# A change to a kernel

A Trainium2 kernel in raw Bass. Each change is traced through the code before it is run; then its result is given, and at the end why.

## The inputs

From the reference program:

~~~python
kernel_name = 'mk_vit_tower_d1_tok_img768_r4_ecd18a'
~~~

The reference program's inputs, by name, type and shape:

~~~text
x: float32 [2, 32, 128, 128]
L0_tok_conv_w: float32 [128, 32, 8, 8]
L0_tok_conv_b: float32 [128]
L0_tok_ln1_g: float32 [2, 128]
L0_tok_ln1_b: float32 [2, 128]
L0_tok_qkv_w: float32 [2, 128, 1536]
L0_tok_out_w: float32 [2, 512, 128]
L0_tok_out_b: float32 [2, 128]
L0_tok_ln2_g: float32 [2, 128]
L0_tok_ln2_b: float32 [2, 128]
L0_tok_ff1_w: float32 [2, 128, 512]
L0_tok_ff1_b: float32 [2, 512]
L0_tok_ff2_w: float32 [2, 512, 128]
L0_tok_ff2_b: float32 [2, 128]
L0_tok_lnf_g: float32 [128]
L0_tok_lnf_b: float32 [128]
L0_tok_head_w: float32 [128, 192]
L0_tok_head_b: float32 [192]
L0_attn_W_qkv: float32 [192, 576]
L0_attn_W_out: float32 [192, 192]
L0_attn_b_out: float32 [192]
L0_ffn_w_fc: float32 [768, 192]
L0_ffn_b_fc: float32 [768]
L0_ffn_w_proj: float32 [192, 768]
L0_ffn_b_proj: float32 [192]
L0_ffn_alpha_e: float32 [3]
L0_ffn_alpha_r: float32 [3]
~~~

## The kernel

This version passes the check below. Parts that the changes do not touch are left out, as marked.

~~~python
from contextlib import ExitStack
import numpy as np
import concourse.bass as bass
from concourse import mybir
F32 = mybir.dt.float32
F32R = mybir.dt.float32r
U8 = mybir.dt.uint8
ALU = mybir.AluOpType
ACT = mybir.ActivationFunctionType
AX_X = mybir.AxisListType.X
P = 128
IMAGES, LAYERS = 2, 2
CHANNELS, SIDE, PATCH = 32, 128, 8
TOKENS = (SIDE // PATCH) ** 2
TILES = TOKENS // P
# ... lines 16 to 36 left out
STEPS = IMAGES * LAYERS
# ... lines 38 to 59 left out
def build(nc, small, embed0, patches1, qkv_w, rest_w, rows, mix, fc_w, proj_w, head_w, aqkv_w, aout_w, out):
    with ExitStack() as ctx:
# ... lines 62 to 94 left out
        projw_raw = sb("projw_raw", [P, HC, E])
# ... lines 96 to 168 left out
        loaded = {n: sem(f"loaded_{n}") for n in (
            ["small", "mix", "rows", "fc", "proj", "head", "aqkv", "aout", "qkv1"]
# ... lines 171 to 175 left out
        mixing = sem("mixing")
        split_hi, split_lo = ({n: sem(f"{n}_{part}") for n in ("qkv0_q", "qkv0_k", "qkv0_v", "qkv1", "ff1_0", "ff1_1", "aqkv", "fc")}
                              for part in ("hi", "lo"))
        fc_mixed = sem("fc_mixed")
        mixed_weights = sem("mixed_weights")
        conv_done = sem("conv_done")
        x_ready = sems("x_ready")
        moments, rstd_ready, xn_ready, turned, tile0_ready, tile1_ready, norm_ready, yT_lo_ready = (
            sems(n) for n in ("moments", "rstd_ready", "xn_ready", "turned", "tile0_ready", "tile1_ready",
                              "norm_ready", "yT_lo_ready"))
# ... lines 186 to 210 left out
        cw3_done, cw3_ready, qz3_turned, qzT3_ready, out3_done, fc_done, hid3_ready, proj_done = (
            sem(n) for n in ("cw3_done", "cw3_ready", "qz3_turned", "qzT3_ready", "out3_done", "fc_done",
                             "hid3_ready", "proj_done"))
        def LN1(l):
            return 2 * l
        def LN2(l):
            return 2 * l + 1
        LNF, LN3, LN4 = 2 * LAYERS, 2 * LAYERS + 1, 2 * LAYERS + 2
        TURNED = {LNF: 3 * LAYERS + 1, LN3: 3 * LAYERS + 3, LN4: 3 * LAYERS + 5}
        TURNED.update({LN1(l): 3 * l + 2 for l in range(LAYERS)})
        TURNED.update({LN2(l): 3 * l + 3 for l in range(LAYERS)})
        LOW = {LN3: 2 * LAYERS + 1, LN4: 2 * LAYERS + 2}
        LOW.update({n: n + 1 for n in range(2 * LAYERS)})
# ... lines 224 to 230 left out
        def _(sp):
# ... lines 232 to 251 left out
            sp.dma_start(qkvw[1][:], qkv_w[1]).then_inc(loaded["qkv1"], 16)
# ... lines 253 to 266 left out
        def _(pe):
# ... lines 268 to 296 left out
            def turn_norm1(i, l, banks):
                for t in range(TILES):
                    pe.wait_ge(xn_ready[i], XN[LN1(l)] + t + 1)
# ... lines 300 to 371 left out
            def ff1_begin(l, i):
                pe.wait_ge(split_lo[f"ff1_{l}"], 1)
# ... lines 374 to 379 left out
            def ff1_end(l, i):
                pe.wait_ge(yT_lo_ready[i], LOW[LN2(l)])
# ... lines 382 to 425 left out
            def wait_norm3_low(i, n):
                pe.wait_ge(yT_lo_ready[i], LOW[n])
            def qk3(i):
                pe.wait_ge(split_lo["aqkv"], EPC)
# ... lines 430 to 463 left out
                mm.then_inc(qz3_turned, 1)
            def attend3(i):
                pe.wait_ge(cw3_ready, i + 1)
                pe.wait_ge(qzT3_ready, i + 1)
                for t in range(TILES):
                    for c in range(ECH):
                        mm = nc.tensor.matmul(VB[1][:, t * E:(t + 1) * E], qzT3[i][:, c, t * P:(t + 1) * P],
                                              cw3[i][:, c, :], start=(c == 0), stop=(c == ECH - 1))
                mm.then_inc(out3_done, 1)
            def fc3_part(i, hc, which):
                return product3(FB[i][hc // 2][:, (hc % 2) * TOKENS:(hc % 2 + 1) * TOKENS], i, which, slice(0, TOKENS),
                                fcw_parts, slice(hc * P, (hc + 1) * P), True)
            def fc3_chunk(i, hc):
                fc3_part(i, hc, "high")
                return fc3_part(i, hc, "low")
            def proj3(i, c, tiles=range(TILES)):
                pe.wait_ge(hid3_ready, HC * i + c + 1)
                for t in tiles:
                    mm = nc.tensor.matmul(QB[t][:, 0:E], hid3[i][:, c, t * P:(t + 1) * P],
                                          projw[:, c, :], start=(c == 0), stop=(c == HC - 1))
                    if c == HC - 1:
                        mm.then_inc(proj_done, 1)
            def values(l, i, t, which):
                if which == "high" and l == 0:
                    pe.wait_ge(split_hi["qkv0_v"], 1)
                elif l == 0:
                    pe.wait_ge(split_lo["qkv0_v"], 1)
                return v_part(l, i, t, which)
            warm_up(CB)
            conv(0)
            conv(1, 0, 6)
            pe.wait_ge(loaded["small"], 16)
            turn_norm1(0, 0, VB)
            conv(1, 6, 9)
            pe.wait_ge(tile0_ready[0], 1)
            pe.wait_ge(tile1_ready[0], 1)
            pe.wait_ge(split_hi["qkv0_k"], 1)
            k_part(0, 0, 2, "high")
            k_part(0, 0, 0, "high")
            conv(1, 9, 10, (1,))
            pe.wait_ge(split_lo["qkv0_k"], 1)
            k_part(0, 0, 2, "weight_low")
            k_part(0, 0, 0, "weight_low")
            pe.wait_ge(yT_lo_ready[0], LOW[LN1(0)])
            k_part(0, 0, 2, "low")
            k_chunk(0, 0, 3).then_inc(k_done[0], 1)
            k_part(0, 0, 0, "low")
            k_chunk(0, 0, 1).then_inc(k_done[0], 1)
            pe.wait_ge(split_hi["qkv0_q"], 1)
            q_part(0, 0, 0, "high")
            values(0, 0, 1, "high")
            pe.wait_ge(split_lo["qkv0_q"], 1)
            q_part(0, 0, 0, "weight_low")
            q_part(0, 0, 0, "low").then_inc(q_done[0], 1)
            q_part(0, 0, 1, "high")
            q_part(0, 0, 1, "weight_low")
            q_part(0, 0, 1, "low").then_inc(q_done[0], 1)
            v_part(0, 0, 0, "high")
            conv(1, 10, 11, (1,))
            values(0, 0, 0, "weight_low")
            conv(1, 9, 10, (0,))
            v_part(0, 0, 0, "low").then_inc(v_done[0], 1)
            conv(1, 10, 11, (0,))
            turn_k(0, 0, 0)
            turn_k(0, 0, 1)
            v_part(0, 0, 1, "weight_low")
            v_part(0, 0, 1, "low").then_inc(v_done[0], 1)
            conv(1, 11, 13)
            for t in range(TILES):
                context(0, 0, t)
            for t in range(TILES):
                conv(1, 13, KCONV, (t,))
            turn_q(0, 0, 0)
            pe.wait_ge(x_ready[1], TILES)
            context_out(0, 0)
            turn_q(0, 0, 1)
            attend(0, 0, 0)
            turn_norm1(1, 0, HALVES)
            attend(0, 0, 1)
            for s in range(1, STEPS):
# ... lines 544 to 555 stand in the diff
                k_part(l, i, 2, "low")
                k_chunk(l, i, 3).then_inc(k_done[i], 1)
                k_part(l, i, 0, "low")
                k_part(l, i, 1, "high")
                k_part(l, i, 1, "weight_low")
# ... lines 561 to 566 stand in the diff
                q_part(l, i, 1, "weight_low")
                v_part(l, i, 0, "high")
                q_part(l, i, 1, "low").then_inc(q_done[i], 1)
                v_part(l, i, 0, "weight_low")
                turn_norm(ip, LN2(lp), SB_)
                v_part(l, i, 0, "low").then_inc(v_done[i], 1)
                v_part(l, i, 1, "weight_low")
                turn_k(l, i, 0)
                ff1_begin(lp, ip)
                turn_k(l, i, 1)
                v_part(l, i, 1, "low").then_inc(v_done[i], 1)
                ff1_end(lp, ip)
                for t in range(TILES):
                    context(l, i, t)
                ff2(lp, ip, FF2)
                turn_q(l, i, 0)
                context_out(l, i)
                turn_q(l, i, 1)
                attend(l, i, 0)
                if s < STEPS - 1:
                    turn_norm1(1 - i, (s + 1) // 2, HALVES)
                    attend(l, i, 1)
            attend(1, 1, 1)
            turn_norm(0, LNF, CB)
            offset_through_head()
            head(0)
            turn_norm(1, LN2(1), QB[0])
            ff1_begin(1, 1)
            ff1_end(1, 1)
            turn_norm3(0, LN3, T3)
            ff2(1, 1, FF2_LAST)
            pe.wait_ge(split_lo["aqkv"], EPC)
            pe.wait_ge(end_zeroed, 2)
            wait_norm3(0, LN3)
            qk3_part(0, 0, "high")
            qk3_part(0, 1, "high")
            wait_norm3_low(0, LN3)
            qk3_part(0, 0, "low").then_inc(qk3_done, 1)
            pe.wait_ge(x_new[1], TILES * LAYERS)
            v3_part(0, 0, "high")
            qk3_part(0, 1, "low").then_inc(qk3_done, 1)
            turn_norm(1, LNF, CB)
            v3_part(0, 0, "low").then_inc(v3_done, 1)
            v3_part(0, 1, "high")
            head(1)
            v3_part(0, 1, "low").then_inc(v3_done, 1)
            k3_over_tokens(0)
            context3(0)
            context_out3(0)
            turn_q3(0)
            turn_norm3(1, LN3, T3)
            attend3(0)
            wait_norm3(1, LN3)
            wait_norm3_low(1, LN3)
            for t in range(TILES):
                qk3_part(1, t, "high")
                qk3_part(1, t, "low").then_inc(qk3_done, 1)
            v3_part(1, 0, "high")
            v3_part(1, 0, "low").then_inc(v3_done, 1)
            pe.wait_ge(h2_ready[0], 1)
            v3_part(1, 1, "high")
            turn_norm3(0, LN4, T4)
            v3_part(1, 1, "low").then_inc(v3_done, 1)
            k3_over_tokens(1)
            context3(1)
            pe.wait_ge(split_lo["fc"], EPC)
            wait_norm3(0, LN4)
            wait_norm3_low(0, LN4)
            fc3_chunk(0, 2)
            fc3_chunk(0, 0)
            fc3_part(0, 1, "high")
            context_out3(1)
            fc3_part(0, 3, "high")
            turn_q3(1)
            fc3_part(0, 1, "low").then_inc(fc_done, 1)
            fc3_part(0, 3, "low").then_inc(fc_done, 1)
            fc3_chunk(0, 4)
            attend3(1)
            pe.wait_ge(mixed_weights, 1)
            proj3(0, 0)
# ... lines 647 to 671 left out
        def _(dve):
            def add_moments(i, n, src, t, width, ready, count):
                dve.wait_ge(ready, count)
                if n in (LN1(0), LN3):
# ... lines 676 to 685 left out
            def norm_apply(i, n, src, width):
                dve.wait_ge(rstd_ready[i], n + 1)
                for t in range(TILES):
                    nc.vector.tensor_scalar(xn[i][:, t, 0:width], src[:, t, 0:width], mv[i][:, t, 0:1],
                                            rstd[i][:, t:t + 1], ALU.subtract, ALU.mult).then_inc(xn_ready[i], 1)
# ... lines 691 to 700 left out
            def norm1_tile0(i, l, bankof):
                g, b = col("ln1_g", l), col("ln1_b", l)
                dve.wait_ge(turned[i], TURNED[LN1(l)] - 1)
                nc.vector.tensor_scalar(yT_hi[i][:, 0:P], bankof[:, 0:P], g, b, ALU.mult, ALU.add).then_inc(tile0_ready[i], 1)
                nc.vector.tensor_scalar(yT[i][:, 0:P], bankof[:, 0:P], g, b, ALU.mult, ALU.add).then_inc(tile0_ready[i], 1)
            def norm1_low(i, l):
                dve.wait_ge(tile0_ready[i], 2 * l + 2)
                dve.wait_ge(tile1_ready[i], 2 * l + 2)
                nc.vector.tensor_tensor(yT_lo[i][:], yT[i][:], yT_hi[i][:].bitcast(F32),
                                        ALU.subtract).then_inc(yT_lo_ready[i], 1)
            def norm2_low(i, l):
                dve.wait_ge(norm_ready[i], 2 * l + 2)
                nc.vector.tensor_tensor(yT_lo[i][:], yT[i][:], yT_hi[i][:].bitcast(F32),
                                        ALU.subtract).then_inc(yT_lo_ready[i], 1)
# ... lines 715 to 718 left out
            def norm3_low(i, n, c, bankof):
# ... lines 720 to 722 left out
                else:
                    nc.vector.tensor_tensor(yT3_end[i][REST:P, :], bankof[0:REST, 0:TOKENS],
                                            yT3_end[i][0:REST, :].bitcast(F32), ALU.subtract).then_inc(yT_lo_ready[i], 1)
            def weight_low_part(name, n, raw, hi, lo):
                dve.wait_ge(split_hi[name], n)
                nc.vector.tensor_tensor(lo, raw, hi.bitcast(F32), ALU.subtract).then_inc(split_lo[name], 1)
# ... lines 729 to 732 left out
            def mix_alpha():
# ... lines 734 to 736 left out
                nc.vector.tensor_tensor(alpha[:].rearrange("p (i j) -> p i j", i=len(EMBED)),
                                        e.unsqueeze(2).to_broadcast(shape), r.unsqueeze(1).to_broadcast(shape),
                                        ALU.mult).then_inc(mixing, 1)
            def mix_masks():
                dve.wait_ge(mixing, 1)
                dve.wait_ge(loaded["mix"], 16)
                nc.vector.tensor_tensor(weighted[:], mix_sb[:], alpha[:].unsqueeze(1).to_broadcast([P, NMIX, MIX]),
                                        ALU.mult).then_inc(mixing, 1)
            def mix_sum():
                dve.wait_ge(mixing, 2)
                nc.vector.tensor_reduce(coef[:], weighted[:], AX_X, ALU.add).then_inc(mixing, 1)
# ... lines 748 to 772 left out
            def v_to_sbuf(l, i, t):
                dve.wait_ge(v_done[i], TILES * l + t + 1)
                nc.vector.tensor_scalar(vtok[i][:, t, :], VB[t][:], DH ** -0.5, None, ALU.mult).then_inc(vtok_odd_ready[i], 1)
# ... lines 776 to 786 left out
            def context_scaled(l, i, c):
                dve.wait_ge(cw_done[i], l + 1)
                dve.wait_ge(rksum_ready[i], l + 1)
                nc.vector.tensor_scalar(cw[i][:, c, :], WB[c % 2][:, (c // 2) * D:(c // 2 + 1) * D], rksum[i][:, c:c + 1],
                                        None, ALU.mult).then_inc(cw1_ready[i], 1)
# ... lines 792 to 801 left out
            def h_from_head(i, t):
# ... lines 803 to 805 left out
                nc.vector.scalar_tensor_tensor(out=h[i][:, t, :], in0=HB[i][:, t * E:(t + 1) * E], scalar=rstd[i][:, t:t + 1],
                                               in1=headb[:], op0=ALU.mult, op1=ALU.add).then_inc(h_ready[i], 1)
# ... lines 808 to 815 left out
            def q3_times_k_sum(i):
                dve.wait_ge(ksum3_done, i + 1)
                nc.vector.scalar_tensor_tensor(out=qks3[i], in0=KB[1][:, 0:E].unsqueeze(1).to_broadcast([P, TILES, E]),
                                               scalar=1.0, in1=qk3[i][:, :, 0:E], op0=ALU.add,
                                               op1=ALU.mult).then_inc(z3_chain, 1)
# ... lines 821 to 831 left out
            def z3_apply(i):
                dve.wait_ge(z3_chain, 4 * i + 4)
                nc.vector.tensor_tensor(qz3[i].rearrange("p t (h d) -> p t h d", d=D3), qk3_q(i),
                                        z3[i][:].unsqueeze(3).to_broadcast([P, TILES, H3, D3]), ALU.mult).then_inc(qz3_ready, 1)
            def qk3_q(i):
                return qk3[i][:, :, 0:E].rearrange("p t (h d) -> p t h d", d=D3)
            def kv3_masked(i):
                dve.wait_ge(kv3_done, i + 1)
                nc.vector.tensor_tensor(kv3[i][:], KB[0][0:EC, 0:ECH * EC].rearrange("p (c e) -> p c e", c=ECH),
                                        headmask.unsqueeze(1).to_broadcast([EC, ECH, EC]),
                                        ALU.mult).then_inc(kv3_ready, 1)
# ... lines 843 to 871 left out
            norm_stats(0, LN1(0), x[0], D, x_ready[0], 1, 1)
            norm_apply(0, LN1(0), x[0], D)
# ... lines 874 to 877 left out
            for s in range(STEPS):
# ... lines 879 to 882 left out
                if s:
                    norm_apply(ip, LN2(lp), x[ip], D)
# ... lines 885 to 889 left out
                if s:
# ... lines 891 to 899 left out
                    for t in range(TILES):
                        add_ff(lp, ip, t, FF2)
                        add_moments(ip, LN1(lp + 1), x[ip], t, D, x_new[ip], TILES * lp + t + 1)
                    for t in range(TILES):
                        close_moments(ip, LN1(lp + 1), t, D, t + 1)
                else:
# ... lines 906 to 916 left out
                    norm_stats(1, LN1(0), x[1], D, x_ready[1], 1, 1)
                    mix_masks()
                context_scaled(l, i, 1)
                if s < STEPS - 1:
                    norm_apply(1 - i, LN1((s + 1) // 2), x[1 - i], D)
# ... lines 922 to 926 left out
                if s < STEPS - 1:
                    norm1_tile0(1 - i, (s + 1) // 2, SB_)
                    norm1_low(1 - i, (s + 1) // 2)
                add_moments(i, LN2(l), x[i], 0, D, x_mid[i], TILES * l + 1)
                add_attention(l, i, 1)
                close_moments(i, LN2(l), 0, D, 1)
                add_moments(i, LN2(l), x[i], 1, D, x_mid[i], TILES * l + 2)
                close_moments(i, LN2(l), 1, D, 3)
            norm_apply(1, LN2(1), x[1], D)
# ... lines 936 to 939 left out
            norm2_low(1, 1)
# ... lines 941 to 984 left out
            k3_guard(1)
            z3_from_denominator(1)
            z3_apply(1)
            q3_to_sbuf(1)
            add_attention3(1)
            norm_stats(1, LN4, h[1], E, h2_ready[1], 1, 0)
            norm_apply(1, LN4, h[1], E)
            norm3_high(1, LN4, 0, T4[0])
            for c in range(EPC):
                norm3_low(1, LN4, c, T4[c])
            add_ff3(0)
            add_ff3(1)
        @block.scalar
        def _(act):
            def load_table(func):
                nc.scalar.activation(table_in[:], minus_half[:], func).then_inc(table_loaded, 1)
            def norm1_tile1(i, l, bankof):
                g, b = col("ln1_g", l), col("ln1_b", l)
                at = slice(P, 2 * P)
                act.wait_ge(turned[i], TURNED[LN1(l)])
                nc.scalar.activation(yT_hi[i][:, at], bankof[:, at], ACT.Identity, bias=b, scale=g).then_inc(tile1_ready[i], 1)
                nc.scalar.activation(yT[i][:, at], bankof[:, at], ACT.Identity, bias=b, scale=g).then_inc(tile1_ready[i], 1)
            def norm2_high(i, l, bankof):
                act.wait_ge(turned[i], TURNED[LN2(l)])
                nc.scalar.activation(yT_hi[i][:], bankof[:, 0:TOKENS], ACT.Identity, bias=col("ln2_b", l),
                                     scale=col("ln2_g", l)).then_inc(norm_ready[i], 1)
            def norm2_full(i, l, bankof):
                act.wait_ge(turned[i], TURNED[LN2(l)])
                nc.scalar.activation(yT[i][:], bankof[:, 0:TOKENS], ACT.Identity, bias=col("ln2_b", l),
                                     scale=col("ln2_g", l)).then_inc(norm_ready[i], 1)
            def normf(i, bankof):
                act.wait_ge(turned[i], TURNED[LNF])
                nc.scalar.activation(yT[i][:], bankof[:, 0:TOKENS], ACT.Copy, scale=col("lnf_g")).then_inc(norm_ready[i], 1)
            def norm3_high(i, n, c, bankof):
                act.wait_ge(turned[i], TURNED[n] - EPC + c + 1)
                rows = (P, REST)[c]
                nc.scalar.activation((yT3_hi, yT3_end)[c][i][0:rows, :], bankof[0:rows, 0:TOKENS],
                                     ACT.Copy).then_inc(hi3_ready[c], 1)
            def q3_to_sbuf(i):
                act.wait_ge(qz3_turned, i + 1)
                nc.scalar.activation(qzT3[i][:].rearrange("p c t -> p (c t)"),
                                     QB[0][0:EC, 0:ECH * TOKENS], ACT.Copy).then_inc(qzT3_ready, 1)
            def weight_high_part(name, raw, hi):
                nc.scalar.activation(hi, raw, ACT.Copy).then_inc(split_hi[name], 1)
            def k_exp(l, i):
                for c in (2, 3, 0, 1):
                    act.wait_ge(nkmax_ready[i], 2 * l + 2 - c // 2)
                    nc.scalar.activation(kexp[i][:, c, :], KB[c // 2][:, (c % 2) * TOKENS:(c % 2 + 1) * TOKENS],
                                         ACT.Exp, bias=nkmax[i][:, c:c + 1],
                                         accum_out=ksum[i][:, c:c + 1]).then_inc(kexp_ready[i], 1)
            def q_exp(l, i, t):
                act.wait_ge(qsub_ready, TILES * step(l, i) + t + 1)
                nc.scalar.activation(q[i][:, t, :], q[i][:, t, :], ACT.Exp).then_inc(qexp_ready, 1)
            def v_to_sbuf(l, i, t):
                act.wait_ge(v_done[i], TILES * l + t + 1)
                nc.scalar.activation(vtok[i][:, t, :], VB[t][:], ACT.Copy, scale=DH ** -0.5).then_inc(vtok_even_ready[i], 1)
            def context_scaled(l, i, c):
                act.wait_ge(cw_done[i], l + 1)
                act.wait_ge(rksum_ready[i], l + 1)
                if c == 3:
                    act.wait_ge(cw1_ready[i], l + 1)
                nc.scalar.activation(cw[i][:, c, :], WB[c % 2][:, (c // 2) * D:(c // 2 + 1) * D], ACT.Copy,
                                     scale=rksum[i][:, c:c + 1]).then_inc(cw_ready[i], 1)
            def q_to_sbuf(l, i, t):
                act.wait_ge(q_turned[i], TILES * l + t + 1)
                nc.scalar.activation(qT[i][:, t, :], QB[t][:], ACT.Copy).then_inc(qT_ready[i], 1)
            def gelu(l, i):
                for c in range(FC):
                    act.wait_ge(ff1_done[i], 2 * l + c // 2 + 1)
                    src = (SB_ if c < 2 else CB)
                    nc.scalar.activation(hid[i][:, c, :], src[:, (c % 2) * TOKENS:(c % 2 + 1) * TOKENS], ACT.Gelu,
                                         bias=col("ff1_b", l * FC + c)).then_inc(hid_ready[i], 1)
            def phi3_exp(i, t):
                act.wait_ge(qk3m_ready, TILES * i + t + 1)
                nc.scalar.activation(qk3e[i][:, t, :], qk3m[i][:, t, :], ACT.Exp).then_inc(qk3e_ready, 1)
            def v3_to_sbuf(i, t):
                act.wait_ge(v3_done, TILES * i + t + 1)
                nc.scalar.activation(v3[i][:, t, :], VB[t][:, 0:E], ACT.Copy).then_inc(v3_ready, 1)
            def context3_to_sbuf(i):
                act.wait_ge(cw3_done, i + 1)
                nc.scalar.activation(cw3[i][:].rearrange("p c e -> p (c e)"), VB[0][0:EC, 0:ECH * E],
                                     ACT.Copy).then_inc(cw3_ready, 1)
            def gelu3(i):
                act.wait_ge(mixing, 4)
                for hc in range(HC):
                    act.wait_ge(fc_done, HC // 2 * i + hc // 2 + 1)
                    src = FB[i][hc // 2]
                    nc.scalar.activation(hid3[i][:, hc, :], src[:, (hc % 2) * TOKENS:(hc % 2 + 1) * TOKENS],
                                         ACT.Gelu_apprx_tanh, bias=fcb[:, hc:hc + 1]).then_inc(hid3_ready, 1)
            def qkv1_high_part(third):
                at = slice(third * INNER, (third + 1) * INNER)
                weight_high_part("qkv1", qkvw[1][:, at], qkvw_parts[1][0][:, at])
            def fc_high_part(c):
                act.wait_ge(fc_mixed, c + 1)
                weight_high_part("fc", fcw[:, c, :], fcw_parts[0][:, c, :])
            act.wait_ge(consts_set, 2)
            load_table(ACT.Exp)
            for n in "kqv":
                act.wait_ge(loaded[f"qkv0_{n}"], 16)
                weight_high_part(f"qkv0_{n}", qkvw[0][:, THIRDS[n]], qkvw_parts[0][0][:, THIRDS[n]])
                if n == "k":
                    norm1_tile1(0, 0, VB[1])
            for s in range(STEPS):
                l, i = divmod(s, IMAGES)
                lp, ip = divmod(s - 1, IMAGES)
                k_exp(l, i)
                if s == 0:
                    act.wait_ge(loaded["rest0"], 16)
                    weight_high_part("ff1_0", ff1w_all(0), ff1w_parts[0][0][:])
                if s:
                    norm2_high(ip, lp, SB_)
                    norm2_full(ip, lp, SB_)
                if s:
                    v_to_sbuf(l, i, 0)
                    for t in range(TILES):
                        q_exp(l, i, t)
                    gelu(lp, ip)
                else:
                    q_exp(l, i, 0)
                    v_to_sbuf(l, i, 0)
                    q_exp(l, i, 1)
# ... lines 1106 to 1117 stand in the diff
                q_to_sbuf(l, i, 1)
                if s < STEPS - 1:
                    norm1_tile1(1 - i, (s + 1) // 2, CB)
                if s == 0:
                    qkv1_high_part(0)
                    qkv1_high_part(2)
                elif s < STEPS - 1:
                    load_table(ACT.Exp)
            normf(0, CB)
            norm2_high(1, 1, QB[0])
            norm2_full(1, 1, QB[0])
            gelu(1, 1)
            load_table(ACT.Exp)
# ... lines 1131 to 1142 stand in the diff
            v3_to_sbuf(1, 0)
            norm3_high(0, LN4, 1, T4[1])
            load_table(ACT.Gelu_apprx_tanh)
            context3_to_sbuf(1)
            gelu3(0)
            norm3_high(1, LN4, 1, T4[1])
            gelu3(1)
        @block.gpsimd
        def _(pool):
            def rsqrt(i, n):
                pool.wait_ge(moments[i], 2 * TILES * (n + 1))
                nc.gpsimd.tensor_tensor(rstd[i][:], mv[i][:, :, 1], minus_half[:], ALU.pow).then_inc(rstd_ready[i], 1)
            def after_norm(i, n):
                pool.wait_ge(xn_ready[i], XN[n] + TILES)
            def norm2_low(i, l):
                pool.wait_ge(norm_ready[i], 2 * l + 2)
                nc.gpsimd.tensor_tensor(yT_lo[i][:], yT[i][:], yT_hi[i][:].bitcast(F32),
                                        ALU.subtract).then_inc(yT_lo_ready[i], 1)
            def add_bias(i, name, l, ready, count):
                pool.wait_ge(loaded["rows"], 16)
                pool.wait_ge(ready, count)
                at = ROW[name] + l * D
                nc.gpsimd.tensor_tensor(xb[i][:], x[i][:], rows_sb[:, at:at + D].unsqueeze(1).to_broadcast([P, TILES, D]),
                                        ALU.add).then_inc(xb_ready[i], 1)
            def normalise_q(l, i, t):
                pool.wait_ge(rqsum_ready, TILES * step(l, i) + t + 1)
                nc.gpsimd.tensor_tensor(qn[i][:, t, :].rearrange("p (h d) -> p h d", h=HEADS),
                                        q[i][:, t, :].rearrange("p (h d) -> p h d", h=HEADS),
                                        rqsum[i][:, t, :].unsqueeze(2).to_broadcast([P, HEADS, DH]),
                                        ALU.mult).then_inc(qn_ready[i], 1)
            def add_bias3(i, row, ready, count):
                pool.wait_ge(ready, count)
                nc.gpsimd.tensor_tensor(hb[i][:], h[i][:], row.unsqueeze(1).to_broadcast([P, TILES, E]),
                                        ALU.add).then_inc(hb_ready[i], 1)
            def mix_fc_bias():
                pool.wait_ge(mixing, 3)
                b_fc = small_sb[:, P + EC + COL["b_fc"][0]:P + EC + COL["b_fc"][0] + HC]
                nc.gpsimd.tensor_tensor(fcb[:], proj_mix[:, :, ESEG], b_fc, ALU.mult).then_inc(mixing, 1)
            def mix_proj_bias():
                pool.wait_ge(mixing, 3)
                pool.wait_ge(loaded["rows"], 16)
                b_proj = rows_sb[:, ROW["b_proj"]:ROW["b_proj"] + E].rearrange("p (s n) -> p s n", n=SEG)
                nc.gpsimd.tensor_tensor(projb[:].rearrange("p (s n) -> p s n", n=SEG), b_proj,
                                        bias_mix.unsqueeze(2).to_broadcast([P, ESEG, SEG]),
                                        ALU.mult).then_inc(mixed_weights, 1)
            def mix_fc(c):
                pool.wait_ge(mixing, 3)
                pool.wait_ge(loaded["fc"], 16)
                view = fcw[:, c, :].rearrange("p (s n) -> p s n", n=SEG)
                nc.gpsimd.tensor_tensor(view, view, fc_mix[:, c, :].unsqueeze(2).to_broadcast([P, HSEG, SEG]),
                                        ALU.mult).then_inc(fc_mixed, 1)
            def mix_proj(c):
                pool.wait_ge(mixing, 3)
                pool.wait_ge(loaded["proj"], 16)
                view = projw[:, c, :].rearrange("p (s n) -> p s n", n=SEG)
                part = nc.gpsimd.tensor_tensor(view, view, proj_mix[:, c, 0:ESEG].unsqueeze(2).to_broadcast([P, ESEG, SEG]),
                                               ALU.mult)
                if c == HC - 1:
                    part.then_inc(mixed_weights, 1)
            def weight_low_part(name, n, raw, hi, lo):
                pool.wait_ge(split_hi[name], n)
                nc.gpsimd.tensor_tensor(lo, raw, hi.bitcast(F32), ALU.subtract).then_inc(split_lo[name], 1)
            def third(w, n):
                at = (1, 0, 2)[n] * INNER
                return w[:, at:at + INNER]
            def qkv1_low_part(n):
                weight_low_part("qkv1", n + 1, third(qkvw[1], n), third(qkvw_parts[1][0], n), third(qkvw_parts[1][1], n))
            def aqkv_low_part(c):
                rows = slice(0, (P, REST)[c])
                weight_low_part("aqkv", 1, aqkvw[rows, c, :], aqkvw_parts[0][rows, c, :], aqkvw_parts[1][rows, c, :])
            def fc_low_part(c):
                rows = slice(0, (P, REST)[c])
                weight_low_part("fc", c + 1, fcw[rows, c, :], fcw_parts[0][rows, c, :], fcw_parts[1][rows, c, :])
            b_out = rows_sb[:, ROW["b_out"]:ROW["b_out"] + E]
            pool.wait_ge(loaded["small"], 16)
            pool.wait_ge(consts_set, 2)
            rsqrt(0, LN1(0))
            after_norm(0, LN1(0))
            pool.wait_ge(yT_lo_ready[0], LOW[LN1(0)])
            for n in "qv":
                weight_low_part(f"qkv0_{n}", 1, qkvw[0][:, THIRDS[n]], qkvw_parts[0][0][:, THIRDS[n]],
                                qkvw_parts[0][1][:, THIRDS[n]])
            def next_rsqrt(i, n):
                rsqrt(i, n)
                after_norm(i, n)
            add_bias(0, "out_b", 0, x_ready[0], TILES)
            weight_low_part("ff1_0", 1, ff1w_all(0), ff1w_parts[0][0][:], ff1w_parts[0][1][:])
            for t in range(TILES):
# ... lines 1231 to 1240 stand in the diff
            normalise_q(0, 1, 0)
            add_bias(1, "out_b", 0, x_ready[1], TILES)
# ... lines 1243 to 1284 stand in the diff
            add_bias3(1, projb[:], h2_ready[1], 1)
def _chunks(w, rows):
    return np.ascontiguousarray(w.reshape(w.shape[0] // rows, rows, w.shape[1]).transpose(1, 0, 2))
def _ends_twice(w):
    return np.concatenate([w, w[P:]])
def kernel(**inputs):
    import concourse.bacc as bacc
    from concourse.bass_utils import run_bass_kernel_spmd
    a = {k: np.asarray(v) for k, v in inputs.items()}
    T = "L0_tok_"
    g = SIDE // PATCH
    xt = a["x"].reshape(IMAGES, CHANNELS, g, PATCH, g, PATCH).transpose(0, 1, 3, 5, 2, 4)
    xt = xt.reshape(IMAGES, KCONV * P, TOKENS)
    convT = a[T + "conv_w"].reshape(D, KCONV * P).T
    embed0 = _chunks(np.concatenate([convT, xt[0]], axis=1), P)
    patches1 = _chunks(xt[1], P)
    cols = [a[T + n] for n in ("ln1_g", "ln1_b", "ln2_g", "ln2_b")]
    cols += [a[T + "ff1_b"].reshape(LAYERS * FC, P), a[T + "lnf_g"][None], a[T + "lnf_b"][None],
             a["L0_ffn_b_fc"].reshape(HC, P)]
    headmask = np.zeros((P, EC), np.float32)
    headmask[:EC] = np.kron(np.eye(EC // D3, dtype=np.float32), np.ones((D3, D3), np.float32))
    first_row = np.concatenate([a["L0_ffn_alpha_e"], a["L0_ffn_alpha_r"], a[T + "conv_b"]])
    small = np.concatenate([np.eye(P, dtype=np.float32), headmask, np.concatenate(cols).T,
                            np.broadcast_to(first_row, (P, NALPHA + D))], axis=1)
    rows = np.concatenate([a[T + "out_b"].reshape(-1), a[T + "ff2_b"].reshape(-1), a[T + "head_b"],
                           a["L0_attn_b_out"], a["L0_ffn_b_proj"]])[None]
    qkv_w = a[T + "qkv_w"].copy()
    qkv_w[:, :, 2 * INNER:] = qkv_w[:, :, 2 * INNER:].reshape(LAYERS, D, HEADS, DH)[:, :, V_ORDER].reshape(LAYERS, D, INNER)
    out_w = a[T + "out_w"].reshape(LAYERS, HEADS, DH, D)[:, V_ORDER].reshape(LAYERS, INNER, D)
    rest = [np.concatenate([_chunks(out_w[l], P).reshape(P, -1), a[T + "ff1_w"][l],
                            _chunks(a[T + "ff2_w"][l], P).reshape(P, -1)], axis=1) for l in range(LAYERS)]
    mask_h = np.array([[u < r * e for u in range(HMAX)] for e in EMBED for r in RATIO], np.uint8).T
    mask_e = np.array([[u < e for u in range(E)] for e in EMBED for r in RATIO], np.uint8).T
    masks = np.zeros((P, NMIX, MIX), np.uint8)
    in_e = _ends_twice(mask_e).reshape(EPC, P, 1, MIX).transpose(1, 0, 2, 3)
    masks[:, FC_MIX:PROJ_MIX] = (in_e * mask_h[::SEG]).reshape(P, -1, MIX)
    in_h = mask_h.reshape(HC, P, 1, MIX).transpose(1, 0, 2, 3)
    seg_e = np.concatenate([mask_e[::SEG], np.ones((1, MIX), np.uint8)])
    masks[:, PROJ_MIX:BIAS_MIX] = (in_h * seg_e).reshape(P, -1, MIX)
    masks[:, BIAS_MIX:] = mask_e[::SEG]
    host = {
        "small": small, "embed0": embed0, "patches1": patches1,
        "qkv_w": qkv_w, "rest_w": np.stack(rest), "rows": rows,
        "mix": masks,
        "fc_w": _chunks(_ends_twice(a["L0_ffn_w_fc"].T), P), "proj_w": _chunks(a["L0_ffn_w_proj"].T, P),
        "head_w": a[T + "head_w"], "aqkv_w": _chunks(_ends_twice(a["L0_attn_W_qkv"]), P),
        "aout_w": _chunks(a["L0_attn_W_out"], EC),
    }
    host = {k: np.ascontiguousarray(v) for k, v in host.items()}
    nc = bacc.Bacc("TRN2", target_bir_lowering=False, num_devices=1)
    args = {k: nc.dram_tensor(f"in_{k}", v.shape, U8 if v.dtype == np.uint8 else F32, kind="ExternalInput").ap()
            for k, v in host.items()}
    out = nc.dram_tensor("out_tokens", (IMAGES, P, TILES, E), F32, kind="ExternalOutput").ap()
    build(nc, out=out, **args)
    r = run_bass_kernel_spmd(nc, [{f"in_{k}": v for k, v in host.items()}], core_ids=[0])
    got = r.results[0]["out_tokens"]
    return np.ascontiguousarray(got.transpose(0, 2, 1, 3)).reshape(IMAGES, TOKENS, E)
~~~

## The check

Each version is built for the chip and then run in the instruction-level simulator with its race detector on. The run must end, and the outputs must be finite and agree with the reference within bounds. A version can fail by a data race, a semaphore race, a deadlock, NaN or inf, wrong values, a read of memory that it has not written, or a refusal by the build. The simulator fills memory that was never written with NaN and refuses most reads of bytes that still belong to an earlier tile. The race detector takes semaphore waits and drains, with what follows from them, as order. Queue order serves between TensorE's matmuls and transposes, except in the row-tile case below; on another engine it does not order a compute instruction's write after an earlier compute instruction's read, whatever the distance. It also counts as data races, when nothing orders them, two engines on one PSUM bank and 32-partition quadrant, reads included; two matmuls from different row tiles of one tiling mode into one bank and quadrant; and two Pool instructions in which different Q7 cores both read or both write the same 16 partitions, the cores being counted from each operand's start partition. A wait on an engine's compute instruction covers its earlier compute instructions. Most reads of SBUF or PSUM bytes last written under another tensor's name are refused, padding included.

## Change 1, to the kernel above

~~~diff
--- before.py
+++ after.py
@@ -544,12 +544,14 @@
                 l, i = divmod(s, IMAGES)
                 lp, ip = divmod(s - 1, IMAGES)
                 if l:
-                    pe.wait_ge(split_lo["qkv1"], 3)
+                    pe.wait_ge(split_hi["qkv1"], 3)
                 pe.wait_ge(tile0_ready[i], 2 * l + 1)
                 q_part(l, i, 0, "high")
                 pe.wait_ge(tile1_ready[i], 2 * l + 1)
                 k_part(l, i, 2, "high")
                 k_part(l, i, 0, "high")
+                if l:
+                    pe.wait_ge(split_lo["qkv1"], 1)
                 k_part(l, i, 0, "weight_low")
                 k_part(l, i, 2, "weight_low")
                 pe.wait_ge(yT_lo_ready[i], LOW[LN1(l)])
@@ -561,6 +563,8 @@
                 pe.wait_ge(x_mid[ip], TILES * (lp + 1))
                 v_part(l, i, 1, "high")
                 k_part(l, i, 1, "low").then_inc(k_done[i], 1)
+                if l:
+                    pe.wait_ge(split_lo["qkv1"], 3)
                 q_part(l, i, 0, "weight_low")
                 q_part(l, i, 1, "high")
                 q_part(l, i, 0, "low").then_inc(q_done[i], 1)
@@ -1106,12 +1110,13 @@
                     act.wait_ge(loaded["qkv1"], 16)
                     qkv1_high_part(1)
                 if s == 1:
-                    fc_high_part(0)
                     act.wait_ge(loaded["rest1"], 16)
                     weight_high_part("ff1_1", ff1w_all(1), ff1w_parts[1][0][:])
                 if s == 2:
                     act.wait_ge(loaded["aqkv"], 16)
                     weight_high_part("aqkv", aqkvw, aqkvw_parts[0][:])
+                if s == STEPS - 1:
+                    fc_high_part(0)
                 q_to_sbuf(l, i, 0)
                 for c in (0, 2, 3):
                     context_scaled(l, i, c)
@@ -1131,12 +1136,12 @@
             phi3_exp(0, 0)
             normf(1, CB)
             phi3_exp(0, 1)
-            fc_high_part(1)
             for t in range(TILES):
                 v3_to_sbuf(0, t)
             context3_to_sbuf(0)
             q3_to_sbuf(0)
             norm3_high(1, LN3, 1, T3[1])
+            fc_high_part(1)
             phi3_exp(1, 0)
             phi3_exp(1, 1)
             norm3_high(0, LN4, 0, T4[0])
@@ -1231,10 +1236,9 @@
                 normalise_q(0, 0, t)
             next_rsqrt(1, LN1(0))
             pool.wait_ge(yT_lo_ready[1], LOW[LN1(0)])
-            qkv1_low_part(0)
             next_rsqrt(0, LN2(0))
             add_bias(0, "ff2_b", 0, x_mid[0], TILES)
-            mix_fc(0)
+            qkv1_low_part(0)
             norm2_low(0, 0)
             qkv1_low_part(1)
             qkv1_low_part(2)
@@ -1243,42 +1247,43 @@
             normalise_q(0, 1, 1)
             next_rsqrt(0, LN1(1))
             pool.wait_ge(yT_lo_ready[0], LOW[LN1(1)])
+            next_rsqrt(1, LN2(0))
+            mix_fc(0)
+            norm2_low(1, 0)
             add_bias(1, "ff2_b", 0, x_mid[1], TILES)
-            next_rsqrt(1, LN2(0))
-            mix_proj(4)
             weight_low_part("ff1_1", 1, ff1w_all(1), ff1w_parts[1][0][:], ff1w_parts[1][1][:])
+            normalise_q(1, 0, 0)
             add_bias(0, "out_b", 1, x_new[0], TILES)
-            norm2_low(1, 0)
+            normalise_q(1, 0, 1)
+            next_rsqrt(1, LN1(1))
+            pool.wait_ge(yT_lo_ready[1], LOW[LN1(1)])
+            next_rsqrt(0, LN2(1))
             mix_fc(1)
-            for t in range(TILES):
-                normalise_q(1, 0, t)
-            next_rsqrt(1, LN1(1))
-            next_rsqrt(0, LN2(1))
-            mix_proj(2)
-            mix_proj(0)
-            aqkv_low_part(1)
             norm2_low(0, 1)
             add_bias(0, "ff2_b", 1, x_mid[0], TILES * LAYERS)
-            for t in range(TILES):
-                normalise_q(1, 1, t)
-            mix_fc_bias()
-            mix_proj(1)
+            aqkv_low_part(1)
+            mix_proj(4)
+            normalise_q(1, 1, 0)
+            mix_proj_bias()
+            normalise_q(1, 1, 1)
             add_bias(1, "out_b", 1, x_new[1], TILES)
             aqkv_low_part(0)
+            mix_fc_bias()
             rsqrt(0, LNF)
             next_rsqrt(1, LN2(1))
             add_bias(1, "ff2_b", 1, x_mid[1], TILES * LAYERS)
             next_rsqrt(0, LN3)
-            mix_proj(3)
+            for c in (1, 0, 3):
+                mix_proj(c)
             add_bias3(0, b_out, h_ready[0], TILES)
             rsqrt(1, LNF)
             fc_low_part(0)
             next_rsqrt(1, LN3)
             add_bias3(1, b_out, h_ready[1], TILES)
             fc_low_part(1)
-            mix_proj(5)
             next_rsqrt(0, LN4)
-            mix_proj_bias()
+            for c in (2, 5):
+                mix_proj(c)
             pool.wait_ge(mixed_weights, 2)
             add_bias3(0, projb[:], h2_ready[0], 1)
             next_rsqrt(1, LN4)
~~~

### Trace

1. The diff in order.
 - PE, steps with `l` = 1: `split_lo["qkv1"]` >= 3 becomes `split_hi["qkv1"]` >= 3, then `split_lo` >= 1 before the K weight_low, then >= 3 before the Q weight_low.
 - ACT: `fc_high_part(0)` moves from s == 1 to s == 3; `fc_high_part(1)` moves behind `norm3_high(1, LN3, 1, T3[1])`.
 - Pool, first part: `qkv1_low_part(0)` moves behind `add_bias(0, "ff2_b", 0, ...)`, and `mix_fc(0)` moves later.
 - Pool, long hunk: `next_rsqrt`, `norm2_low`, `add_bias` and `normalise_q` are reordered, with a new wait on `yT_lo_ready[1]`. `mix_proj` now runs in the order 4, 1, 0, 3, 2, 5. `mix_proj_bias` moves from the end to between the two `normalise_q(1, 1, t)`. `mix_fc_bias` moves behind `aqkv_low_part(0)`.
 - No tensor, bank, shape or operand is new, so no space sum is needed.

2. The split weights of `qkv1`. ACT issues high parts 1, 0, 2: `qkv1_high_part(1)` in the s == 0 block, then `qkv1_high_part(0)` and `(2)`. Value 3 covers all thirds, so the "high" products at s = 2 are ordered.
 Does `split_lo` >= 1 mean the K third? `third(w, n)` uses `(1, 0, 2)[n]`, so `qkv1_low_part(0)` writes third 1 after `split_hi` >= 1, where ACT wrote third 1. PE uses `THIRDS[n]` names elsewhere; that K is third 1 follows if the layout is q, k, v, though the line defining `THIRDS` is left out. The first weight_low uses after `split_lo` >= 1 are K chunks 0, 2, 3, 1. Q and V weight_low follow the wait for 3. With q, k, v order this closes.

3. Can the later `qkv1_low_part(0)` stall? Pool first runs `next_rsqrt(0, LN2(0))` and `add_bias(0, "ff2_b", 0, x_mid[0], TILES)`; both depend on step 0 attention. The PE wait stands at s = 2. The parts finish around `norm2_low(0, 0)`, whose `norm_ready[0]` >= 2 comes from ACT in s = 1. No cycle.

4. `mix_fc` and the fc split. `mix_fc(0)` follows `next_rsqrt(1, LN2(0))`, and `mix_fc(1)` follows `next_rsqrt(0, LN2(1))`. ACT's `fc_high_part(0)` at s = 3 waits `fc_mixed` >= 1, already issued earlier on Pool with no dependence on s = 3. `fc_high_part(1)` waits for 2. Pool's `fc_low_part(0)` waits `split_hi["fc"]` >= 1, and `fc_low_part(1)` waits for 2.
 Does Pool block ACT there? ACT must first pass `norm3_high(1, LN3, 1, ...)`, which needs `turn_norm3(1, LN3, T3)`, hence `next_rsqrt(1, LN3)`; Pool issues that before `fc_low_part(1)`. Image 0's `q3_to_sbuf(0)` and `context3_to_sbuf(0)` need PE and DVE work of image 0 only, on the printed lines. It closes.

5. Pool order of the middle steps. `norm2_low(1, 0)` waits `norm_ready[1]` >= 2, set by ACT in s = 2 after `turn_norm(1, LN2(0), SB_)`. The PE reaches that after its s = 1 reads of `yT_lo[1]`, so the overwrite is ordered. `normalise_q(1, 0, 0)`, then `add_bias(0, "out_b", 1, x_new[0], TILES)`, then `normalise_q(1, 0, 1)`: `x_new[0]` = 2 comes from `add_ff` in DVE's s = 1 section, earlier than s = 2's Q sums. The new wait on `yT_lo_ready[1]` is met by `norm1_low(1, 1)`, which DVE issues before `add_moments(0, LN2(1), ...)`. No deadlock shows.

6. `mix_fc_bias` moves: it makes `mixing` 4, awaited by `gelu3`, far later. `aqkv_low_part(1)` and `(0)` wait `split_hi["aqkv"]` >= 1, set at s == 2. Both close.

7. The counter `mixed_weights`. Two increments exist: `if c == HC - 1: part.then_inc(mixed_weights, 1)` in `mix_proj`, and the one in `mix_proj_bias`. The chunk list 0..5 puts HC at 6. Before the change, Pool ran `mix_proj(5)` as the last chunk, then `next_rsqrt(0, LN4)`, then `mix_proj_bias`. Value 1 therefore meant that all six chunks of `projw` were scaled.
 After it, `mix_proj_bias` runs in s = 3 ahead of `normalise_q(1, 1, 1)` and takes the counter to 1. At that point only `mix_proj(4)` has been issued. `mix_proj(5)` takes it to 2.

8. The reader: `pe.wait_ge(mixed_weights, 1)` and then `proj3(0, 0)`. `proj3(i, c)` multiplies by `projw[:, c, :]` after `hid3_ready` only. Is there another route that orders PE behind the chunks?
 Chunks 1, 0, 3 precede `rsqrt(1, LNF)` and `next_rsqrt(0, LN4)` on Pool. PE passes `wait_norm3(0, LN4)` before the fc products, which depends on `rstd_ready[0]` for LN4; a wait on an engine's compute instruction covers its earlier compute instructions. Chunks 4, 1, 0, 3 are thus ordered, and `proj3(0, 0)` itself is safe.
 Chunks 2 and 5 are issued after `next_rsqrt(0, LN4)`: `for c in (2, 5): mix_proj(c)`. The next Pool signals are `mixed_weights` 2, awaited by Pool itself, then `hb_ready[0]` and the rsqrt for `(1, LN4)`.

9. Does `hid3_ready` carry them? `gelu3(0)` waits `mixing` >= 4 and `fc_done`; the latter rests on `fc_low_part(1)` and LN4 of image 0, all earlier on Pool. `attend3(1)` waits `cw3_ready` and `qzT3_ready`, fed by PE, DVE and ACT. None reaches `mix_proj(2)` or `mix_proj(5)`.
 `projw[:, 2, :]` and `projw[:, 5, :]` are written in place by Pool and read by PE with nothing between on the printed lines. PE calls behind `proj3(0, 0)` are left out, but image 0 must read chunks 2 and 5 with start at c == 0 and stop at c == 5. The only printed guard is for value 1. The Trainium skill's overview page says engines run independently and synchronise only through semaphores, so no queue order joins Pool and PE here.

10. Ranking. Waits elsewhere close, and no hang appears. Could this be a semaphore race instead? Both increments come from Pool in one order, so the value 1 has one possible producer; it is simply the wrong one. An unordered read of `projw` against Pool's writes is what the detector should report, on any timing. Wrong values would only follow from it. The forecast is a data race on `projw`.

Verdict before the run: it fails with a data race (chance of passing: 5 in 100).

### Result

The version failed with a data race.

~~~text
RaceCondition: Single-core race (core 0)
READ(projw_raw) without proper synchronization with prior op WRITE(projw_raw) which is Pool instruction #59, but this READ is only synchronized with Pool instructions through #58.
Prior Instruction I-1872 :  PL TensorTensor wait:S[loaded_proj]>=16 out=[dt.float32@projw_raw_set+384:[[1152, 128], [1, 192]]] in=[dt.float32@projw_raw_set+384:[[1152, 128], [1, 192]], dt.float32@coef_set+42:[[66, 128], [1, 4], [0, 48]]] op=AluOpType.mult 
Current Instruction I-887 :  PE Matmult wait:S[hid3_ready]>=3 out=[dt.float32@bank2_set:[[512, 128], [1, 192]]] in=[dt.float32@projw_raw_set+384:[[1152, 128], [1, 192]], dt.float32@patches1_sb_set+512:[[4096, 128], [1, 128]]] start_tensor_calc=False stop_tensor_calc=False tile_size=(128, 128) tile_position=(0, 0) 
~~~

## Trying a fix

Steps 7 and 8 found it: offset 384 is 2 * 192, so Pool #59 is `mix_proj(2)`, and PE's read in `proj3(0, 2)`, waiting `hid3_ready` >= 3, is ordered only through #58. The wait for `mixed_weights` needs value 2, which `mix_proj(5)` supplies.

~~~diff
--- before.py
+++ after.py
@@ -647,5 +647,5 @@
             fc3_chunk(0, 4)
             attend3(1)
-            pe.wait_ge(mixed_weights, 1)
+            pe.wait_ge(mixed_weights, 2)
             proj3(0, 0)
             fc3_chunk(0, 5).then_inc(fc_done, 1)
~~~

Value 2 is reached only after `mix_proj(5)`, the last chunk, so PE is ordered behind all six in-place writes before any `proj3`. Both increments come from Pool in order. Pool needs only `xn_ready[0]` for LN4 ahead of chunks 2 and 5, and PE already depends on that, so no cycle appears. What remains is a race on a left-out line or in shared memory that this late fault hid; most of the reordered program had already run by then. Chance of passing: 90 in 100.

The patched version passed the check.

The run confirms that with PE waiting for `mixed_weights` 2 the whole check passes; the patched version was not run on a chip. It cures the fault and keeps every reordering. Given up is any overlap of `proj3(0, 0)` with Pool's chunks 2 and 5; a wait for 2 just before chunk 2's product is another place, which was not run. The forecast's "Pool needs only `xn_ready[0]`" is false: `rsqrt` also waits `moments[0]`. That PE depends on that norm was inferred from left-out lines.

## Why change 1 failed

The deciding rule, from the code: a wait covers the compute instruction whose increment meets its value and the compute instructions before it on that engine, so the wait for 1 covers only the first producer and what precedes it. Before the change that producer was the last chunk, with `mix_proj_bias` behind it. A chip could be harmed too (not run): the Trainium skill's big-picture page says engines synchronise only through semaphores, so PE may read unscaled weights.

The trace in hindsight. The forecast of a data race was right. Steps 7 to 9 decided it: the two producers of `mixed_weights`, the chunks ordered through LN4, and chunk 2 left open. The message shows chunk 2. It does not name chunk 5, and the PE lines that read it are left out, so step 9's "nothing between" is not shown for it. Step 2's "PE uses `THIRDS[n]` names elsewhere" is not borne out by the printed code: the printed uses are ACT's and Pool's. Step 4's "work of image 0 only" is false: ahead of `context3(0)` and `turn_q3(0)`, PE must pass `pe.wait_ge(x_new[1], TILES * LAYERS)`, `turn_norm(1, LNF, CB)` and `head(1)`. Step 2 rested on the left-out `THIRDS`, step 8 on the left-out `wait_norm3`, and step 9 on the left-out later `proj3` calls. The patched version keeps the reorderings of steps 3 to 6, and the check raises nothing against them.

To carry over. When a change reorders instructions that increment one semaphore, recount which producer meets each waited value, list the writes that the earlier producer no longer covers, and ask whether another wait still orders each of them.
